# A change to a kernel

A Trainium2 kernel in raw Bass. Each change is traced through the code before it is run; then its result is given, and at the end why.

## The inputs

From the reference program:

~~~python
kernel_name = 'mk_flamingo_gated_d2_seqx_r8_1de002'
~~~

The reference program's inputs, by name, type and shape:

~~~text
x: float32 [32, 64, 512]
ctx_4096: float32 [32, 64, 512]
g_xattn: float32 [2]
g_ffn: float32 [2]
L0_xattn_Wq: float32 [512, 64]
L0_xattn_Wk: float32 [512, 64]
L0_xattn_Wv: float32 [512, 64]
L0_xattn_Wo: float32 [64, 512]
L0_xattn_bo: float32 [64]
L0_xattn_g: float32 [1, 64, 1]
L0_ffn_W_res: float32 [16, 512]
L0_ffn_W_pre: float32 [4, 512]
L0_ffn_W_post: float32 [4, 512]
L0_ffn_H_res_base: float32 [4, 4]
L0_ffn_H_pre_base: float32 [4]
L0_ffn_H_post_base: float32 [4]
L0_ffn_gate: float32 [1]
L0_ffn_W_branch: float32 [128, 128]
L1_ffn_gate_w: float32 [16, 512]
L1_ffn_bias: float32 [16]
L1_ffn_Wg: float32 [16, 256, 512]
L1_ffn_Wu: float32 [16, 256, 512]
L1_ffn_Wd: float32 [16, 512, 256]
L1_ffn_Sg: float32 [256, 512]
L1_ffn_Su: float32 [256, 512]
L1_ffn_Sd: float32 [512, 256]
~~~

## The kernel

This version passes the check below. Parts that the changes do not touch are left out, as marked.

~~~python
from contextlib import ExitStack
import concourse.bass as bass
from concourse import mybir
class Count:
    def __init__(self, engine, semaphore):
        self.engine, self.semaphore = engine, semaphore
        self.value, self.index, self.per_turn = 0, 0, 0
    def loop(self, index, per_turn):
        self.index, self.per_turn, self.first = index, per_turn, self.value
    def done(self, turns):
        assert self.value == self.first + self.per_turn, (self.value - self.first, self.per_turn)
        self.value = self.first + turns * self.per_turn
        self.index, self.per_turn = 0, 0
    def mark(self, instruction):
        instruction.then_inc(self.semaphore, 1)
        self.value += 1
        return self.value
    def wait(self, mark=None):
        value = self.value if mark is None else mark
        self.engine.wait_ge(self.semaphore, self.index * self.per_turn + value if self.per_turn else value)
    def link(self, instruction):
        self.mark(instruction)
        self.wait()
def flamingo_program(nc, x, ctx_kv, wq, wk, wv, wo, bo, rms_gain, gates, w24, base24, sig_gate, w_branch,
                     gate_w, bias, wgu, wd, consts, out, stop=None):
    f32, f32r, i32 = mybir.dt.float32, mybir.dt.float32r, mybir.dt.int32
    ALU, ACT, AX = mybir.AluOpType, mybir.ActivationFunctionType, mybir.AxisListType.X
    ROWS, N = x.shape
    P = 128
    T = ROWS // P
    C = 64
    HD = wq.shape[1]
    HC = HD // P
    NC = N // P
    HEADS = 8
    D = HD // HEADS
    SCALE = D ** -0.5
    DH1 = 8
    G1 = C // DH1
    S = 4
# ... lines 41 to 50 left out
    with ctx:
        def sb(name, shape, dt=f32):
            return ctx.enter_context(nc.sbuf_tensor(name, shape, dt))
        def sem(name):
            return ctx.enter_context(nc.semaphore(name))
        x_all = sb("x_all", [P, T, N])
# ... lines 57 to 63 left out
        ident, kv_mask, batch_of = cst[:, 0:P], cst[:, P:2 * P], cst[:, 2 * P:2 * P + 2]
        gts = sb("gts", [P, 4])
        tanh_g = sb("tanh_g", [P, 4])
        bo_sb = sb("bo_sb", [P, 1])
        rg_sb = sb("rg_sb", [P, 1])
        gain0 = sb("gain0", [P, 1])
        w24_sb = sb("w24_sb", [P, NC, 24])
        b24_sb = sb("b24_sb", [P, 24])
        sg_sb = sb("sg_sb", [P, 1])
        sgt = sb("sgt", [P, 4])
        wb_sb = sb("wb_sb", [P, P])
        gw_sb = sb("gw_sb", [P, NC, E])
        gwh = sb("gwh", [P, NC, E], f32r)
        gwl = sb("gwl", [P, NC, E], f32r)
        bias_sb = sb("bias_sb", [P, E])
# ... lines 79 to 85 stand in the diff
        dve_own = sem("dve_own")
        o_stored = sem("o_stored")
        s_tanh = sem("s_tanh")
        s_mt = sem("s_mt")
        s_mtc = sem("s_mtc")
        sctx_ready = sem("sctx_ready")
# ... lines 92 to 94 left out
        ek_ready = sem("ek_ready")
        tk_done = sem("tk_done")
        evk = sem("evk")
        qp_done = sem("qp_done")
        qsub_done = sem("qsub_done")
        eq_ready = sem("eq_ready")
        rq_ready = sem("rq_ready")
        p_ready = sem("p_ready")
        tq_done = sem("tq_done")
        evq = sem("evq")
        ctx_high = sem("ctx_high")
        y_high = sem("y_high")
        y32_ready = sem("y32_ready")
        g_done = sem("g_done")
        gsb_done = sem("gsb_done")
# ... lines 110 to 115 stand in the diff
        nm1_ready = sem("nm1_ready")
        e1_ready = sem("e1_ready")
        ct_done = sem("ct_done")
        ct_copied = sem("ct_copied")
        e1t_done = sem("e1t_done")
        e1t_copied = sem("e1t_copied")
        kv_done = sem("kv_done")
        kv_copied = sem("kv_copied")
# ... lines 124 to 129 left out
        def at(tensor, t, *rest):
            alone = isinstance(t, int) and len(tensor.shape) > 2
            return tensor[(slice(None), t if alone else bass.ds(t, 1), *rest)]
        def rsqrt(own, v, y, a, b):
            own.link(nc.vector.tensor_scalar(y.bitcast(i32), v.bitcast(i32), 1, None, ALU.logical_shift_right))
            own.link(nc.vector.tensor_scalar(y.bitcast(i32), y.bitcast(i32), -1.0, 1597463007.0, ALU.mult, ALU.add))
            for _ in range(4):
                own.link(nc.vector.tensor_tensor(a, y, y, ALU.mult))
                own.link(nc.vector.tensor_tensor(b, a, v, ALU.mult))
                own.link(nc.vector.tensor_scalar(a, b, -0.5, 1.5, ALU.mult, ALU.add))
                own.link(nc.vector.tensor_tensor(y, y, a, ALU.mult))
        def ln_rstd(own, t0=0, t1=T):
            v, p, q = ln_tmp[:, 0, t0:t1], ln_tmp[:, 1, t0:t1], ln_tmp[:, 1, T + t0:T + t1]
            own.link(nc.vector.tensor_scalar(v, mv[:, t0:t1, 1], LN_EPS, None, ALU.add))
            rsqrt(own, v, rstd[:, t0:t1], p, q)
        O = ExitStack()
        o_all = O.enter_context(nc.sbuf_tensor("o_all", [P, T, N], f32))
        ss = O.enter_context(nc.sbuf_tensor("ss", [P, T, 2 * NC], f32))
        own = Count(nc.vector, dve_own)
        A = ExitStack()
        with A:
            def sa(name, shape, dt=f32):
                return A.enter_context(nc.sbuf_tensor(name, shape, dt))
            ct = sa("ct", [P, 2, N])
            wq32 = sa("wq32", [P, HD])
            wk32 = sa("wk32", [P, HD])
            wqh, wql = sa("wqh", [P, HD], f32r), sa("wql", [P, HD], f32r)
            wkh, wkl = sa("wkh", [P, HD], f32r), sa("wkl", [P, HD], f32r)
            wv_sb = sa("wv_sb", [P, HC, C])
            wo_sb = sa("wo_sb", [P, HC, C])
            mt = sa("mt", [P, HEADS, C])
            y32 = sa("y32", [P, N])
            sctx = sa("sctx", [P, 2, N], f32r)
            sy = sa("sy", [P, 2, N], f32r)
            ctxT = sa("ctxT", [P, 2, NC, P])
            e1 = sa("e1", [P, N])
            e1T = sa("e1T", [P, NC, P])
            nm1 = sa("nm1", [P, 1])
            s1 = sa("s1", [P, 2])
            nmax = sa("nmax", [P, 8])
            sk = sa("sk", [P, 8])
            rsk = sa("rsk", [P, 4])
            ek = sa("ek", [P, 2, N])
            ekT = sa("ekT", [P, 4, NC, P])
            mx = sa("mx", [P, 2, HEADS])
            qs = sa("qs", [P, 2, HD])
            eq = sa("eq", [P, 4, HD])
            sumq = sa("sumq", [P, 4, HEADS])
            rq = sa("rq", [P, 4, HEADS])
            pq_sb = sa("pq_sb", [P, 4, HD])
            pT = sa("pT", [P, 8, HC, P])
# ... lines 181 to 186 stand in the diff
            def tiles(engine, tile, own=None, per_pair=0):
                tile(0, 0)
                tile(1, 1)
                with engine.Fori(1, T // 2 - 1) as u:
                    if own:
                        own.loop(u - 1, per_pair)
# ... lines 193 to 198 left out
            def real(t, s, behind):
                return not isinstance(t, int) or 0 <= 8 * t + s - behind < 8 * T
            with nc.Block() as block:
                @block.sync
                def _(sp):
                    for dst, src in ((cst, consts), (wk32, wk), (wq32, wq), (bo_sb, bo), (rg_sb, rms_gain), (gts, gates),
                                     (b24_sb, base24), (sg_sb, sig_gate), (wb_sb, w_branch), (bias_sb, bias)):
# ... lines 206 to 220 left out
                        refill(2 * u, 0)
                        refill(2 * u + 1, 1)
                NW = 14 * 16
                @block.tensor
                def _(pe):
                    pe.wait_ge(dma_w, NW)
# ... lines 227 to 241 stand in the diff
                    def prep2(t, parity):
                        pe.wait_ge(ct_copied, t + 1)
                        pe.wait_ge(e1_ready, t + 1)
                        for i in range(NC):
                            last = nc.tensor.transpose(pm[:, i * P:(i + 1) * P], e1[:, i * P:(i + 1) * P], ident)
                        last.then_inc(e1t_done, 1)
                    def prep3(t, parity):
                        pe.wait_ge(e1t_copied, t + 1)
                        for i in range(NC):
                            last = nc.tensor.matmul(pm[:, 0:P], e1T[:, i, :], ctxT[:, parity, i, :],
                                                    start=(i == 0), stop=(i == NC - 1))
                        last.then_inc(kv_done, 1)
                    def tile(t, parity):
# ... lines 255 to 267 stand in the diff
                                nc.tensor.matmul(pq[s % 2][:, :], sy[:, b, c * P:(c + 1) * P], wqh[:, :],
                                                 start=True, stop=False)
                                nc.tensor.matmul(pq[s % 2][:, :], sy[:, b, c * P:(c + 1) * P], wql[:, :],
                                                 start=False, stop=True).then_inc(qp_done, 1)
                                pe.wait_ge(sctx_ready, j + 1)
                                at_least(pe, ek_ready, g)
                                nc.tensor.matmul(pk[:, :], wkh[:, c * P:(c + 1) * P], sctx[:, b, :],
# ... lines 275 to 311 stand in the diff
                                                            ctxT[:, tp, i, C * bb:C * bb + C],
# ... lines 313 to 325 stand in the diff
                    prep2(0, 0)
                    prep3(0, 0)
                    tiles(nc.tensor, tile)
                @block.scalar
                def _(act):
                    act.wait_ge(dma_w, NW)
# ... lines 332 to 338 stand in the diff
                        if not isinstance(t, int) or t > 0:
                            at_least(act, g_done, 8 * t - 8)
                        nc.scalar.activation(ctxT[:, parity, :, :], pm[:, :].rearrange("p (i c) -> p i c", c=P),
                                             ACT.Copy).then_inc(ct_copied, 1)
                        act.wait_ge(nm1_ready, t + 1)
                        at_least(act, e1t_done, t)
                        nc.scalar.activation(e1[:, :], ct[:, parity, :], ACT.Exp, bias=nm1[:, :],
                                             accum_out=s1[:, 0:1]).then_inc(e1_ready, 1)
                    def prep2(t, parity):
                        act.wait_ge(e1t_done, t + 1)
                        at_least(act, kv_done, t)
                        nc.scalar.activation(e1T[:, :, :], pm[:, :].rearrange("p (i c) -> p i c", c=P),
                                             ACT.Copy).then_inc(e1t_copied, 1)
                    def high(source, parts, b, ready):
                        r = slice(C * b, C * b + C)
                        nc.scalar.activation(parts[r, b, :], source[r, :], ACT.Copy).then_inc(ready, 1)
                    def high_parts(t, parity, b):
                        at_least(act, kp_done, 8 * t + 4 * b - 4)
                        high(ct[:, parity, :], sctx, b, ctx_high)
                        act.wait_ge(y32_ready, t + 1)
                        at_least(act, qp_done, 8 * t + 4 * b - 4)
                        high(y32, sy, b, y_high)
                    def tile(t, parity):
# ... lines 362 to 404 stand in the diff
                    prep2(0, 0)
                    tiles(nc.scalar, tile)
                @block.gpsimd
# ... lines 408 to 418 stand in the diff
                                                        ALU.mult).then_inc(p_ready, 1)
                    tiles(nc.gpsimd, tile)
                @block.vector
                def _(dve):
                    dve.wait_ge(dma_w, NW)
                    for w, hi, lo in ((wk32, wkh, wkl), (wq32, wqh, wql)):
                        own.link(nc.vector.tensor_copy(hi[:, :], w[:, :]))
                        own.mark(nc.vector.tensor_tensor(lo[:, :], w[:, :], hi[:, :].bitcast(f32), ALU.subtract))
                    own.link(nc.vector.tensor_copy(gwh[:, :, :], gw_sb[:, :, :]))
                    own.mark(nc.vector.tensor_tensor(gwl[:, :, :], gw_sb[:, :, :], gwh[:, :, :].bitcast(f32), ALU.subtract))
                    dve.wait_ge(s_tanh, 1)
                    own.link(nc.vector.tensor_scalar(gain0[:, :], rg_sb[:, :], tanh_g[:, 0:1], float(C) ** 0.5,
# ... lines 431 to 438 left out
                    def low(source, parts, b, ready):
                        r, q = slice(C * b, C * b + C), slice(C * (1 - b), C * (1 - b) + C)
                        nc.vector.tensor_tensor(parts[q, b, :], source[r, :], parts[r, b, :].bitcast(f32),
                                                ALU.subtract).then_inc(ready, 1)
# ... lines 443 to 448 left out
                    def prep(t, parity):
                        dve.wait_ge(ctx_loaded[parity], 16 * (t // 2 + 1) if isinstance(t, int) else 8 * (t - parity) + 16)
                        at_least(dve, e1_ready, t)
                        nc.vector.tensor_reduce(nm1[:, :], ct[:, parity, :], AX, ALU.max, negate=True).then_inc(nm1_ready, 1)
                        at_least(dve, sy_ready, 2 * t)
                        nc.vector.tensor_scalar(y32[:, :], at(x_all, t), at(mv, t, slice(0, 1)), at(rstd, t),
                                                ALU.subtract, ALU.mult).then_inc(y32_ready, 1)
                    def prep_kv(t):
                        dve.wait_ge(kv_done, t + 1)
                        dve.wait_ge(e1_ready, t + 1)
                        own.link(nc.vector.reciprocal(s1[:, 1:2], s1[:, 0:1]))
                        nc.vector.scalar_tensor_tensor(out=at(kv1_all, t), in0=pm[:, 0:P], scalar=s1[:, 1:2], in1=kv_mask,
                                                       op0=ALU.mult, op1=ALU.mult).then_inc(kv_copied, 1)
                    def tile(t, parity):
                        for s in range(8):
                            b, c = s // 4, s % 4
                            g, j = 8 * t + s, 2 * t + b
                            k = (s - 1) % 4
                            if real(t, s, 0):
                                dve.wait_ge(kp_done, g + 1)
                                nc.vector.tensor_reduce(nmax[:, s:s + 1], pk[:, :], AX, ALU.max,
                                                        negate=True).then_inc(kmax_ready, 1)
# ... lines 471 to 492 stand in the diff
                                at_least(dve, o_done, 4 * j - 8)
                                for half in range(2):
# ... lines 495 to 522 stand in the diff
                            if isinstance(t, int) and t == 0 and s == 6:
                                ln_rstd(own, 4, T)
                    prep(0, 0)
                    low_ctx(0, 0, 0)
                    low_y(0, 0)
                    prep_kv(0)
                    tiles(nc.vector, tile, own, 42)
        def at_least(engine, semaphore, value):
            if not isinstance(value, int) or value > 0:
                engine.wait_ge(semaphore, value)
        def turns(engine, n, body, own=None, per_turn=0):
# ... lines 534 to 540 left out
        def row_stats(own, t, place):
            nc.vector.sem_inc(waits_over)
            own.link(nc.vector.bn_stats(stats[:, place, :], at(x_all, t)))
            nc.vector.sem_inc(waits_over)
            own.link(nc.vector.bn_aggr(moments[:, place, :], stats[:, place, :]))
            own.mark(nc.vector.tensor_scalar(at(mv, t), moments[:, place, :], 1.0, None, ALU.mult))
        def dump(where):
            if stop == where:
                with nc.Block() as block2:
                    @block2.sync
                    def _(sp):
                        if where == "A":
                            sp.dma_start(out.rearrange("(t p) n -> p t n", p=P), o_all[:, :, :]).then_inc(out_stored, 16)
# ... lines 554 to 566 left out
        r_all = O.enter_context(nc.sbuf_tensor("r_all", [P, T, 2 * NC], f32))
        rt = O.enter_context(nc.sbuf_tensor("rt", [P, 2, 2 * NC, C], f32))
        scaled = O.enter_context(nc.sbuf_tensor("scaled", [P, 2, N], f32))
# ... lines 570 to 573 left out
        with nc.Block() as block:
            @block.scalar
            def _(act):
                act.wait_ge(norm_ready, 1)
                def step(t, parity, reuse):
                    if reuse:
                        act.wait_ge(spread, t - 1)
                    nc.scalar.activation(rt[:, parity, :, :],
                                         r_all[:, t if isinstance(t, int) else bass.ds(t, 1), :].rearrange(
                                             "p a k -> p (a k)" if not isinstance(t, int) else "p k -> p k")
                                         .unsqueeze(2).broadcast_to([P, 2 * NC, C]), ACT.Copy).then_inc(rt_ready, 1)
# ... lines 585 to 590 left out
            def _(pe):
                def step(t, parity, reuse):
# ... lines 593 to 595 left out
                    for i in range(NC):
                        last = nc.tensor.matmul(psum[parity][:, i * P:(i + 1) * P],
                                                rt[:, parity, 2 * i:2 * i + 2, :].rearrange("p b c -> p (b c)"),
                                                ident, start=True, stop=True)
# ... lines 600 to 606 left out
            def _(dve):
                flat, rflat = ss[:, :, :].rearrange("p t k -> p (t k)"), r_all[:, :, :].rearrange("p t k -> p (t k)")
# ... lines 609 to 611 left out
                def pair(u):
                    for parity in range(2):
                        t = 2 * u + parity
                        dve.wait_ge(spread, t + 1)
                        nc.vector.tensor_tensor(scaled[:, parity, :], at(o_all, t), psum[parity][:, :],
                                                ALU.mult).then_inc(x_normed, 1)
                        dve.wait_ge(x_normed, t + 1)
                        own.link(nc.vector.scalar_tensor_tensor(out=at(x_all, t), in0=scaled[:, parity, :],
                                                                scalar=gain0[:, :], in1=at(x_all, t),
                                                                op0=ALU.mult, op1=ALU.add))
                        row_stats(own, t, parity)
                turns(nc.vector, T // 2, pair, own, 8)
                own.wait()
# ... lines 625 to 637 left out
        with ExitStack() as R:
            y4 = R.enter_context(nc.sbuf_tensor("y4", [P, GROUP, N], f32))
            yT = R.enter_context(nc.sbuf_tensor("yT", [P, GROUP, NC, P], f32))
            y_ready, y_turned, yT_ready, lg_done, lg_copied = (
                sem(n) for n in ("y_ready", "y_turned", "yT_ready", "lg_done", "lg_copied"))
            with nc.Block() as block:
                @block.vector
                def _(dve):
                    def group(u):
                        at_least(dve, y_turned, GROUP * u)
                        for i in range(GROUP):
                            t = GROUP * u + i
                            nc.vector.tensor_scalar(y4[:, i, :], at(x_all, t), at(mv, t, slice(0, 1)), at(rstd, t),
                                                    ALU.subtract, ALU.mult).then_inc(y_ready, 1)
# ... lines 652 to 655 left out
                    own.link(nc.vector.tensor_scalar(v, ms, RMS_EPS, None, ALU.add))
# ... lines 657 to 663 left out
                def _(pe):
                    def group(u):
# ... lines 666 to 672 left out
                        def logits(i):
# ... lines 674 to 683 left out
                def _(act):
                    def group(u):
                        def copy(i):
# ... lines 687 to 689 left out
                            nc.scalar.activation(yT[:, i, :, :].rearrange("p c n -> p (c n)"), psum[i][:, :],
                                                 ACT.Copy).then_inc(yT_ready, 1)
                        def logits(i):
                            at_least(act, lg_done, GROUP * u + i + 1)
                            nc.scalar.activation(at(lg, GROUP * u + i), psum[4 + i][:, 0:24],
                                                 ACT.Copy).then_inc(lg_copied, 1)
# ... lines 696 to 700 left out
        with ExitStack() as R:
            def rb(name, shape):
                return R.enter_context(nc.sbuf_tensor(name, shape, f32))
# ... lines 704 to 721 left out
            with nc.Block() as block:
# ... lines 723 to 743 left out
                def _(dve):
                    V = nc.vector
                    def ask(instruction, wait=True):
                        instruction.then_inc(to_act, 1)
                        calls.value += 1
                        if wait:
                            calls.wait()
# ... lines 751 to 761 left out
                    with V.Fori(0, (ITERS - 1) // BLOCK) as k:
# ... lines 763 to 774 left out
                        ask(V.tensor_copy(cb[:, 0:1], csum[:, 0:1]), wait=False)
# ... lines 776 to 801 left out
        with ExitStack() as R:
# ... lines 803 to 806 left out
            with nc.Block() as block:
                @block.tensor
                def _(pe):
                    with nc.tensor.Fori(0, T // 2) as u:
                        for i in range(2):
                            t = 2 * u + i
                            at_least(pe, xp_ready, t + 1)
                            nc.tensor.transpose(psum[i][:, 0:P], xp[:, i, :], ident).then_inc(xp_turned, 1)
# ... lines 815 to 818 left out
                def _(act):
                    with nc.scalar.Fori(0, T // 2) as u:
                        for i in range(2):
                            at_least(act, xp_turned, 2 * u + i + 1)
                            nc.scalar.activation(xpT[:, i, :], psum[i][:, 0:P], ACT.Copy).then_inc(xpT_ready, 1)
                @block.vector
                def _(dve):
                    V = nc.vector
                    with V.Fori(0, T // 2) as u:
                        own.loop(u, 2 * (1 + S - 1 + S * S + S + 3))
                        for i in range(2):
# ... lines 830 to 847 left out
                            for j in range(S):
                                for k in range(S):
                                    if j:
                                        own.wait(marks[k])
# ... lines 852 to 855 left out
                            for k in range(S):
                                own.wait(marks[k])
# ... lines 858 to 860 left out
                            own.wait()
                            row_stats(own, t, i)
                        own.done(T // 2)
                    own.wait()
# ... lines 865 to 868 left out
        with ExitStack() as R:
            def rc(name, shape):
                return R.enter_context(nc.sbuf_tensor(name, shape, f32))
# ... lines 872 to 881 left out
            with nc.Block() as block:
# ... lines 883 to 909 left out
                def _(act):
                    def group(u):
                        b = GROUP * u
                        def exps(i):
# ... lines 914 to 916 left out
                            nc.scalar.activation(e4[:, i, :], q4[:, i, :], ACT.Exp).then_inc(exp_rdy, 1)
                        def copy(i):
# ... lines 919 to 921 left out
                            nc.scalar.activation(qT[:, i, :], psum[2 + i % 2][:, :], ACT.Copy).then_inc(qT_rdy, 1)
# ... lines 923 to 925 left out
                def _(pool):
                    def group(u):
                        b = GROUP * u
                        def probs(i):
# ... lines 930 to 932 left out
                            nc.gpsimd.tensor_copy(kvf[:, i, :], at(kv1_all, b + i)).then_inc(kvf_rdy, 1)
# ... lines 934 to 941 left out
                def _(dve):
                    V = nc.vector
                    def group(u):
                        b = GROUP * u
                        def norm(i):
                            if i == 0:
                                at_least(dve, y_trn, b)
                            V.tensor_scalar(y4[:, i, :], at(x_all, b + i), at(mv, b + i, slice(0, 1)), at(rstd, b + i),
                                            ALU.subtract, ALU.mult).then_inc(y_rdy, 1)
                        def shift(i):
# ... lines 952 to 955 left out
                            V.tensor_tensor(grouped(q4[:, i, :]), grouped(psum[i % 2][:, :]), spread_g(mx4[:, i, :]),
                                            ALU.subtract).then_inc(sub_rdy, 1)
                        def sums_(i):
# ... lines 959 to 962 left out
                            V.reciprocal(rc4[:, i, :], su4[:, i, :]).then_inc(rcp_rdy, 1)
                        def update(i):
                            at_least(dve, o_rdy, b + i + 1)
                            V.scalar_tensor_tensor(out=at(x_all, b + i), in0=psum[4 + i % 2][:, :],
                                                   scalar=tanh_g[:, 1:2], in1=at(x_all, b + i),
                                                   op0=ALU.mult, op1=ALU.add).then_inc(x_rdy, 1)
# ... lines 969 to 972 left out
                    own.wait()
# ... lines 974 to 979 left out
        with ExitStack() as R:
            def rd(name, shape):
                return R.enter_context(nc.sbuf_tensor(name, shape, f32))
# ... lines 983 to 991 left out
            with nc.Block() as block:
                @block.vector
                def _(dve):
                    V = nc.vector
                    def group(u):
                        b = GROUP * u
                        def norm(i):
                            if i == 0:
                                at_least(dve, y_trn, b)
                            V.tensor_scalar(y4[:, i, :], at(x_all, b + i), at(mv, b + i, slice(0, 1)), at(rstd, b + i),
                                            ALU.subtract, ALU.mult).then_inc(y_rdy, 1)
                        def low(i):
                            at_least(dve, hi_rdy, b + i + 1)
                            cols = bass.ds((b + i) * P, P)
                            V.tensor_tensor(xl[:, :, cols], psum[i][:, :].rearrange("p (c n) -> p c n", n=P),
                                            xh[:, :, cols].bitcast(f32), ALU.subtract).then_inc(lo_rdy, 1)
                        staggered(((norm, 0), (low, 1)))
                        at_least(dve, sco_rdy, u + 1)
                        V.tensor_copy(sc[:, bass.ds(b, GROUP), :],
                                      psum[5][:, 0:GROUP * E].rearrange("p (t e) -> p t e", e=E)).then_inc(sco_cp, 1)
# ... lines 1012 to 1025 left out
                    own.wait()
# ... lines 1027 to 1030 left out
                    own.wait()
# ... lines 1032 to 1041 left out
                def _(act):
                    def group(u):
                        b = GROUP * u
                        for i in range(GROUP):
                            at_least(act, y_trn, b + i + 1)
                            nc.scalar.activation(xh[:, :, bass.ds((b + i) * P, P)],
                                                 psum[i][:, :].rearrange("p (c n) -> p c n", n=P),
                                                 ACT.Copy).then_inc(hi_rdy, 1)
                        at_least(act, gate_rdy, u + 1)
                        nc.scalar.activation(s16[:, :], psum[4][0:E, :], ACT.Copy).then_inc(gate_cp, 1)
# ... lines 1052 to 1054 left out
                    nc.scalar.activation(flat_sc, flat_sc, ACT.Exp, scale=-1.0).then_inc(exp_ans, 1)
# ... lines 1056 to 1083 left out
        with ExitStack() as R:
# ... lines 1085 to 1105 left out
            with nc.Block() as block:
# ... lines 1107 to 1123 left out
                def _(pool):
                    def split(n, parity):
# ... lines 1126 to 1130 left out
                        nc.gpsimd.tensor_tensor(wl[parity][:, :], w32[:, :], wh[parity][:, :].bitcast(f32),
                                                ALU.subtract).then_inc(w_split, 1)
# ... lines 1133 to 1179 left out
                def _(act):
                    def expert(n, parity, carry):
                        for tb in range(TB):
                            for ic in range(IC):
# ... lines 1184 to 1186 left out
                                nc.scalar.activation(sg2[:, ic, :], psum[2 * ic][:, :], ACT.Silu).then_inc(silu_done, 1)
                    all_experts(nc.scalar, expert)
                @block.vector
                def _(dve):
                    V = nc.vector
                    def hidden(n, tb, ic):
# ... lines 1193 to 1199 left out
                        V.tensor_tensor(zl[:, tb % 2, ic, :], z32[:, ic, :], zh[:, tb % 2, ic, :].bitcast(f32),
                                        ALU.subtract).then_inc(z_ready, 1)
                    def add(n, tb):
                        for tt in range(4):
                            t = 4 * tb + tt
                            dve.wait_ge(down_done, 4 * (TB * n + tb) + tt + 1)
                            V.scalar_tensor_tensor(out=x_all[:, t, :], in0=psum[4 + tt][:, :],
                                                   scalar=at(cw, n, slice(t, t + 1)), in1=x_all[:, t, :],
                                                   op0=ALU.mult, op1=ALU.add).then_inc(acc_done, 1)
# ... lines 1209 to 1218 left out
def kernel(x, ctx_4096, g_xattn, g_ffn, L0_xattn_Wq, L0_xattn_Wk, L0_xattn_Wv, L0_xattn_Wo, L0_xattn_bo, L0_xattn_g,
# ... lines 1220 to 1231 left out
    B, C, N = x.shape
    H = L1_ffn_Sg.shape[1]
    I = L1_ffn_Sg.shape[0]
    E = L1_ffn_Wg.shape[0]
    P = 128
# ... lines 1237 to 1274 left out
~~~

## The check

Each version is built for the chip and then run in the instruction-level simulator with its race detector on. The run must end, and the outputs must be finite and agree with the reference within bounds. A version can fail by a data race, a semaphore race, a deadlock, NaN or inf, wrong values, a read of memory that it has not written, or a refusal by the build. The simulator fills memory that was never written with NaN and refuses most reads of bytes that still belong to an earlier tile.

## Change 1, to the kernel above

~~~diff
--- before.py
+++ after.py
@@ -79,7 +79,7 @@
         lg = sb("lg", [P, T, 24])
         cw = sb("cw", [P, E + 1, T])
         psum = [ctx.enter_context(nc.psum_tensor(f"bank{i}", [P, 512], f32)) for i in range(8)]
-        pk, pq, trk, trq, pg, po, pm = psum[0], psum[1:3], *psum[3:8]
+        pk, pq, tr, pg, po, pm = psum[0], psum[1:3], psum[3], psum[4], psum[5:7], psum[7]
         dma_w = sem("dma_w")
         dma_x = [sem(f"dma_x{i}") for i in range(4)]
         ctx_loaded = [sem(f"ctx_loaded{i}") for i in range(2)]
@@ -110,6 +110,10 @@
         a_done = sem("a_done")
         at_done = sem("at_done")
         o_done = sem("o_done")
+        ot_ready = sem("ot_ready")
+        o_turned = sem("o_turned")
+        half_summed = sem("half_summed")
+        quarters_ready = sem("quarters_ready")
         sq_ready = sem("sq_ready")
         ssq_done = sem("ssq_done")
         ss_copied = sem("ss_copied")
@@ -181,6 +185,9 @@
             g_sb = sa("g_sb", [P, HD])
             aT = sa("aT", [P, 2, HC, C])
             sq = sa("sq", [P, N])
+            oT = sa("oT", [P, N])
+            halves = sa("halves", [P, HEADS, D // 2])
+            quarters = sa("quarters", [P, 2, HEADS, D // 4])
             def at_least(engine, semaphore, value):
                 if not isinstance(value, int) or value > 0:
                     engine.wait_ge(semaphore, value)
@@ -227,15 +234,15 @@
                     for half in range(2):
                         for h in range(HEADS):
                             r = D * (h % 2)
-                            last = nc.tensor.matmul((pk, trk)[h % 2][C * half:C * half + C, C * (h // 2):C * (h // 2) + C],
+                            last = nc.tensor.matmul((pk, tr)[h % 2][C * half:C * half + C, C * (h // 2):C * (h // 2) + C],
                                                     wv_sb[r:r + D, h // 2, :], wo_sb[r:r + D, h // 2, :],
                                                     start=True, stop=True)
                     last.then_inc(s_mt, 1)
                     pe.wait_ge(s_mtc, 2)
                     def prep(t, parity):
                         pe.wait_ge(ctx_loaded[parity], 16 * (t // 2 + 1) if isinstance(t, int) else 8 * (t - parity) + 16)
+                        at_least(pe, at_done, 2 * t - 1 + (0 if isinstance(t, int) and t == 0 else -1))
                         at_least(pe, kv_copied, t)
-                        at_least(pe, ss_copied, t - 2)
                         for i in range(NC):
                             last = nc.tensor.transpose(pm[:, i * P:(i + 1) * P], ct[:, parity, i * P:(i + 1) * P], ident)
                         last.then_inc(ct_done, 1)
@@ -255,13 +262,13 @@
                         for s in range(8):
                             b, c = s // 4, s % 4
                             g, j = 8 * t + s, 2 * t + b
-                            if c == 2 and real(t, s, 6):
-                                r = slice(C * (1 - b), C * (1 - b) + C)
-                                at_least(pe, gsb_done, j)
-                                for h in range(HC):
-                                    last = nc.tensor.matmul(pg[:, h * P:(h + 1) * P], g_sb[r, h * P:(h + 1) * P],
-                                                            mt[r, 2 * h:2 * h + 2, :], start=True, stop=True)
-                                last.then_inc(a_done, 1)
+                            if real(t, s, 1):
+                                at_least(pe, ek_ready, g)
+                                at_least(pe, evq, g - 3)
+                                for i in range(NC):
+                                    last = nc.tensor.transpose(tr[:, i * P:(i + 1) * P],
+                                                               ek[:, (s - 1) % 2, i * P:(i + 1) * P], ident)
+                                last.then_inc(tk_done, 1)
                             if real(t, s, 0):
                                 pe.wait_ge(sy_ready, j + 1)
                                 at_least(pe, qsub_done, g - 1)
@@ -275,37 +282,29 @@
                                                  start=True, stop=False)
                                 nc.tensor.matmul(pk[:, :], wkl[:, c * P:(c + 1) * P], sctx[:, b, :],
                                                  start=False, stop=True).then_inc(kp_done, 1)
-                            if real(t, s, 1):
-                                at_least(pe, ek_ready, g)
-                                at_least(pe, evk, g - 1)
-                                for i in range(NC):
-                                    last = nc.tensor.transpose(trk[:, i * P:(i + 1) * P],
-                                                               ek[:, (s - 1) % 2, i * P:(i + 1) * P], ident)
-                                last.then_inc(tk_done, 1)
                             if real(t, s, 3):
                                 at_least(pe, p_ready, g - 2)
+                                at_least(pe, evk, g if not isinstance(t, int) else min(g, 8 * T))
                                 at_least(pe, evq, g - 3)
                                 for h in range(HC):
-                                    last = nc.tensor.transpose(trq[:, h * P:(h + 1) * P],
+                                    last = nc.tensor.transpose(tr[:, h * P:(h + 1) * P],
                                                                pq_sb[:, (s - 3) % 4, h * P:(h + 1) * P], ident)
                                 last.then_inc(tq_done, 1)
-                            if real(t, s, 7):
-                                bb, i = (s - 7) % 8 // 4, (s - 7) % 4
-                                jj = 2 * t + bb - (2 if s < 7 else 0)
-                                at_least(pe, at_done, jj + 1)
-                                at_least(pe, evq, g - 6)
-                                if s == 7:
-                                    at_least(pe, sq_ready, t)
+                            if real(t, s, 8):
+                                at_least(pe, at_done, j - 1)
+                                at_least(pe, evq, g - 7)
+                                if s == 0:
+                                    at_least(pe, ss_copied, t - 2)
                                 for h in range(HC):
-                                    last = nc.tensor.matmul(po[C * bb:C * bb + C, i * P:(i + 1) * P],
-                                                            aT[:, bb, h, :], pT[:, (s - 7) % 8, h, :],
+                                    last = nc.tensor.matmul(po[1 - parity][:, c * P + C * b:c * P + C * b + C],
+                                                            pT[:, s, h, :], aT[:, b, h, :],
                                                             start=(h == 0), stop=(h == HC - 1))
                                 last.then_inc(o_done, 1)
                             if real(t, s, 2):
                                 bb, h = (s - 2) % 8 // 4, (s - 2) % 4
                                 at_least(pe, evk, g - 1)
                                 if h == 0:
-                                    at_least(pe, at_done, 2 * t + bb)
+                                    at_least(pe, gsb_done, j - 1)
                                 tp = parity if s > 1 else 1 - parity
                                 for i in range(NC):
                                     last = nc.tensor.matmul(pg[C * bb:C * bb + C, h * P:(h + 1) * P],
@@ -313,13 +312,27 @@
                                                             ekT[:, (s - 2) % 4, i, :],
                                                             start=(i == 0), stop=(i == NC - 1))
                                 last.then_inc(g_done, 1)
-                            if s in (4, 5, 6) and real(t, 0, -8):
-                                (prep, prep2, prep3)[s - 4](t + 1, 1 - parity)
-                            if s == 2 and real(t, 0, 16):
+                            if c == 2 and real(t, s, 6):
+                                r = slice(C * (1 - b), C * (1 - b) + C)
+                                at_least(pe, gsb_done, j)
+                                at_least(pe, at_done, j - 1)
+                                at_least(pe, kv_copied, t + 1 + b if not isinstance(t, int) else min(t + 1 + b, T))
+                                for h in range(HC):
+                                    last = nc.tensor.matmul(pm[:, h * P:(h + 1) * P], g_sb[r, h * P:(h + 1) * P],
+                                                            mt[r, 2 * h:2 * h + 2, :], start=True, stop=True)
+                                last.then_inc(a_done, 1)
+                            if s in (3, 4, 5) and real(t, 0, -8):
+                                (prep, prep2, prep3)[s - 3](t + 1, 1 - parity)
+                            if s == 1 and real(t, 0, 16):
+                                at_least(pe, ot_ready, t - 1)
+                                for i in range(NC):
+                                    last = nc.tensor.transpose(po[parity][:, i * P:(i + 1) * P],
+                                                               oT[:, i * P:(i + 1) * P], ident)
+                                last.then_inc(o_turned, 1)
+                            if s == 3 and real(t, 0, 16):
                                 at_least(pe, sq_ready, t - 1)
-                                at_least(pe, ss_copied, t - 2)
                                 for i in range(NC):
-                                    last = nc.tensor.matmul(pm[:, P + 2 * i:P + 2 * i + 2], sq[:, i * P:(i + 1) * P],
+                                    last = nc.tensor.matmul(po[parity][:, 2 * i:2 * i + 2], sq[:, i * P:(i + 1) * P],
                                                             batch_of, start=True, stop=True)
                                 last.then_inc(ssq_done, 1)
                     prep(0, 0)
@@ -332,7 +345,7 @@
                     nc.scalar.activation(tanh_g[:, :], gts[:, :], ACT.Tanh).then_inc(s_tanh, 1)
                     act.wait_ge(s_mt, 1)
                     for i in range(2):
-                        nc.scalar.activation(mt[:, i:HEADS:2, :], (pk, trk)[i][:, 0:HEADS // 2 * C].rearrange(
+                        nc.scalar.activation(mt[:, i:HEADS:2, :], (pk, tr)[i][:, 0:HEADS // 2 * C].rearrange(
                             "p (h c) -> p h c", c=C), ACT.Copy, scale=SCALE).then_inc(s_mtc, 1)
                     def prep(t, parity):
                         act.wait_ge(ct_done, t + 1)
@@ -362,43 +375,47 @@
                         for s in range(8):
                             b, c = s // 4, s % 4
                             g, j = 8 * t + s, 2 * t + b
-                            if s == 7 and real(t, 0, 8):
-                                at_least(act, o_done, 8 * t)
-                                nc.scalar.activation(at(o_all, t - 1), po[:, :], ACT.Identity,
-                                                     bias=bo_sb[:, :]).then_inc(o_stored, 1)
-                                at_least(act, ssq_done, t - 1)
-                                nc.scalar.activation(sq[:, :], po[:, :], ACT.Square,
-                                                     bias=bo_sb[:, :]).then_inc(sq_ready, 1)
+                            if real(t, s, 1):
+                                at_least(act, tk_done, g)
+                                at_least(act, g_done, g - 4)
+                                nc.scalar.activation(ekT[:, (s - 1) % 4, :, :], tr[:, :].rearrange(
+                                    "p (i c) -> p i c", c=P), ACT.Copy).then_inc(evk, 1)
                             if real(t, s, 0):
                                 act.wait_ge(kmax_ready, g + 1)
                                 at_least(act, tk_done, g - 1)
                                 nc.scalar.activation(ek[:, s % 2, :], pk[:, :], ACT.Exp, bias=nmax[:, s:s + 1],
                                                      accum_out=sk[:, s:s + 1]).then_inc(ek_ready, 1)
-                            if c == 1 and real(t, s, 5):
+                            if real(t, s, 3):
+                                at_least(act, tq_done, g - 2)
+                                at_least(act, o_done, g - 10)
+                                nc.scalar.activation(pT[:, (s - 3) % 8, :, :], tr[:, :].rearrange(
+                                    "p (h c) -> p h c", c=P), ACT.Copy).then_inc(evq, 1)
+                            if real(t, s, 0):
+                                act.wait_ge(qsub_done, g + 1)
+                                at_least(act, p_ready, g - 3)
+                                nc.scalar.activation(eq[:, s % 4, :], qs[:, s % 2, :], ACT.Exp).then_inc(eq_ready, 1)
+                            if c == 2 and real(t, s, 6):
                                 r = slice(C * (1 - b), C * (1 - b) + C)
                                 at_least(act, g_done, 4 * j)
                                 at_least(act, a_done, j - 1)
                                 nc.scalar.activation(g_sb[r, :], pg[r, :], ACT.Copy).then_inc(gsb_done, 1)
-                            if real(t, s, 1):
-                                at_least(act, tk_done, g)
-                                at_least(act, g_done, g - 4)
-                                nc.scalar.activation(ekT[:, (s - 1) % 4, :, :], trk[:, :].rearrange(
-                                    "p (i c) -> p i c", c=P), ACT.Copy).then_inc(evk, 1)
-                            if real(t, s, 0):
-                                act.wait_ge(qsub_done, g + 1)
-                                at_least(act, p_ready, g - 3)
-                                nc.scalar.activation(eq[:, s % 4, :], qs[:, s % 2, :], ACT.Exp).then_inc(eq_ready, 1)
-                            if real(t, s, 3):
-                                at_least(act, tq_done, g - 2)
-                                at_least(act, o_done, g - 10)
-                                nc.scalar.activation(pT[:, (s - 3) % 8, :, :], trq[:, :].rearrange(
-                                    "p (h c) -> p h c", c=P), ACT.Copy).then_inc(evq, 1)
-                            if s == 0 and real(t, s, 0):
+                            if real(t, 0, 16):
+                                if s == 0:
+                                    at_least(act, o_done, 8 * t - 8)
+                                    nc.scalar.activation(oT[:, :], po[parity][:, :], ACT.Copy).then_inc(ot_ready, 1)
+                                if s == 2:
+                                    at_least(act, o_turned, t - 1)
+                                    nc.scalar.activation(at(o_all, t - 2), po[parity][:, :], ACT.Identity,
+                                                         bias=bo_sb[:, :]).then_inc(o_stored, 1)
+                                    at_least(act, ssq_done, t - 2)
+                                    nc.scalar.activation(sq[:, :], po[parity][:, :], ACT.Square,
+                                                         bias=bo_sb[:, :]).then_inc(sq_ready, 1)
+                            if s == 0 and real(t, 0, 0):
                                 high_parts(t, parity, 1)
+                            if s == 3 and real(t, 0, -8):
+                                prep(t + 1, 1 - parity)
                             if s == 4 and real(t, 0, -8):
-                                prep(t + 1, 1 - parity)
                                 high_parts(t + 1, 1 - parity, 0)
-                            if s == 5 and real(t, 0, -8):
                                 prep2(t + 1, 1 - parity)
                     prep(0, 0)
                     high_parts(0, 0, 0)
@@ -408,11 +425,21 @@
                 def _(pool):
                     def tile(t, parity):
                         for s in range(8):
+                            g = 8 * t + s
                             if real(t, s, 1):
-                                g = 8 * t + s
-                                k = (s - 1) % 4
-                                at_least(pool, rq_ready, g)
-                                at_least(pool, tq_done, g - 4)
+                                e = eq[:, (s - 1) % 4, :].rearrange("p (h d) -> p h d", d=D)
+                                at_least(pool, eq_ready, g)
+                                at_least(pool, quarters_ready, g - 1)
+                                nc.gpsimd.tensor_tensor(halves[:, :, :], e[:, :, 0:D // 2], e[:, :, D // 2:D],
+                                                        ALU.add).then_inc(half_summed, 1)
+                                at_least(pool, half_summed, g)
+                                at_least(pool, rq_ready, g - 2)
+                                nc.gpsimd.tensor_tensor(quarters[:, (s - 1) % 2, :, :], halves[:, :, 0:D // 4],
+                                                        halves[:, :, D // 4:D // 2], ALU.add).then_inc(quarters_ready, 1)
+                            if real(t, s, 2):
+                                k = (s - 2) % 4
+                                at_least(pool, rq_ready, g - 1)
+                                at_least(pool, tq_done, g - 5)
                                 nc.gpsimd.tensor_tensor(pq_sb[:, k, :].rearrange("p (h d) -> p h d", d=D),
                                                         eq[:, k, :].rearrange("p (h d) -> p h d", d=D),
                                                         rq[:, k, :].unsqueeze(2).broadcast_to([P, HEADS, D]),
@@ -471,22 +498,7 @@
                                 dve.wait_ge(qp_done, g + 1)
                                 logits = pq[s % 2][:, :].rearrange("p (h d) -> p h d", d=D)
                                 maxima = own.mark(nc.vector.tensor_reduce(mx[:, s % 2, :], logits, AX, ALU.max))
-                            if real(t, s, 1):
-                                at_least(dve, eq_ready, g)
-                                at_least(dve, rq_ready, g - 4)
-                                summed = own.mark(nc.vector.reduce_sum(
-                                    sumq[:, k, :], eq[:, k, :].rearrange("p (h d) -> p h d", d=D), axis=AX))
-                            if real(t, s, 0):
-                                own.wait(maxima)
-                                at_least(dve, eq_ready, g - 1)
-                                nc.vector.tensor_tensor(qs[:, s % 2, :].rearrange("p (h d) -> p h d", d=D), logits,
-                                                        mx[:, s % 2, :].unsqueeze(2).broadcast_to([P, HEADS, D]),
-                                                        ALU.subtract).then_inc(qsub_done, 1)
-                            if real(t, s, 1):
-                                own.wait(summed)
-                                at_least(dve, p_ready, g - 4)
-                                nc.vector.reciprocal(rq[:, k, :], sumq[:, k, :]).then_inc(rq_ready, 1)
-                            if c == 2 and real(t, s, 6):
+                            if c == 3 and real(t, s, 7):
                                 at_least(dve, a_done, j)
                                 at_least(dve, ek_ready, 4 * j)
                                 own.link(nc.vector.reciprocal(rsk[:, :], sk[:, 4 * (1 - b):4 * (1 - b) + 4]))
@@ -495,28 +507,38 @@
                                     r = slice(C * half, C * half + C)
                                     last = nc.vector.tensor_tensor(
                                         aT[r, 1 - b, :, :],
-                                        pg[r, :].rearrange("p (h o) -> p h o", o=P)[:, :, C * half:C * half + C],
+                                        pm[r, :].rearrange("p (h o) -> p h o", o=P)[:, :, C * half:C * half + C],
                                         rsk[r, :].unsqueeze(2).broadcast_to([C, HC, C]), ALU.mult)
                                     if half == 0:
                                         own.mark(last)
                                 last.then_inc(at_done, 1)
+                            if real(t, s, 0):
+                                own.wait(maxima)
+                                at_least(dve, eq_ready, g - 1)
+                                nc.vector.tensor_tensor(qs[:, s % 2, :].rearrange("p (h d) -> p h d", d=D), logits,
+                                                        mx[:, s % 2, :].unsqueeze(2).broadcast_to([P, HEADS, D]),
+                                                        ALU.subtract).then_inc(qsub_done, 1)
+                            if real(t, s, 1):
+                                at_least(dve, quarters_ready, g)
+                                own.link(nc.vector.reduce_sum(sumq[:, k, :], quarters[:, (s - 1) % 2, :, :], axis=AX))
+                                at_least(dve, p_ready, g - 4)
+                                nc.vector.reciprocal(rq[:, k, :], sumq[:, k, :]).then_inc(rq_ready, 1)
                             if real(t, 0, 0):
                                 if s == 1:
                                     low_ctx(t, parity, 1)
                                 if s == 2:
                                     low_y(t, 1)
                             if real(t, 0, -8):
-                                if s == 4:
+                                if s == 3:
                                     prep(t + 1, 1 - parity)
                                 if s == 5:
                                     low_ctx(t + 1, 1 - parity, 0)
+                                    prep_kv(t + 1)
                                 if s == 6:
                                     low_y(t + 1, 0)
-                                if s == 7:
-                                    prep_kv(t + 1)
-                            if s == 3 and real(t, 0, 16):
+                            if s == 4 and real(t, 0, 16):
                                 at_least(dve, ssq_done, t - 1)
-                                nc.vector.tensor_copy(at(ss, t - 2), pm[:, P:P + 2 * NC]).then_inc(ss_copied, 1)
+                                nc.vector.tensor_copy(at(ss, t - 2), po[parity][:, 0:2 * NC]).then_inc(ss_copied, 1)
                             if isinstance(t, int) and t == 0 and s < 6:
                                 tile_stats(4 + 2 * s)
                                 tile_stats(5 + 2 * s)
~~~

### Trace

1. Hunks in order.
- Banks: `tr` = 3 replaces `trk`/`trq`, `pg` = 4, `po` = 5 and 6, `pm` = 7.
- New semaphores: `ot_ready`, `o_turned`, `half_summed`, `quarters_ready`.
- New SBUF: `oT`, `halves`, `quarters`.
- PE start-up: `mt` products go to `pk`/`tr`; `prep` gets an `at_done` wait and loses `ss_copied`.
- PE tile: K transposes move first and share `tr` with the P transposes. O has operands swapped and lag 8. A goes to `pm`. `prep`/`prep2`/`prep3` run at s=3,4,5; `o_turned` is new; ssq goes to `po[parity]`.
- ACT: reordered, with `oT`, then `o_all` and `sq`.
- Pool: halves and quarters; the product lags by 2.
- DVE: reduction over quarters; `aT` at c==3 from `pm`; `prep` at s=3, `prep_kv` at s=5, `ss` copy at s=4.

2. Space. With N=HD=512 and D=64, `oT` takes 2048 bytes, `halves` 8·32·4=1024 and `quarters` 2·8·16·4=1024. Growth is 4 KiB per partition. PSUM still has the same eight banks. Small growth, no sum needed.

3. Does `tr` lose data between its two users? Step g: the K transpose of item g-1 waits `evq >= g-3`. The previous P transpose, at step g-1, was item g-4, whose copy is count g-3. The P transpose then waits `evk >= g`, the copy of this step's K transpose. At g=3 this is evk 3, with K transposes at s=1,2,3. At a middle g=20, evk 20 and evq 17. In the drain `min(g, 8 * T)` caps at 8T, the number of copies. Start-up use is closed by `pe.wait_ge(s_mtc, 2)`. Each overwrite follows its read.

4. Can PE and ACT block each other over `tr`? ACT step g runs evk (`tk_done >= g`, first on PE's step), ek exp (`kmax_ready >= g+1`, after PE's K matmul), pT (`tq_done >= g-2`), then eq (`qsub_done >= g+1`). PE's order is tk, Q/K, tq. PE's `p_ready >= g-2` needs Pool's product of item g-3 at Pool step g-1, which needs `rq_ready >= g-2` from DVE step g-2. DVE step g-2 needs `quarters_ready >= g-2`, made from eq item g-3. All lie in earlier steps, so there is no cycle.

5. Pool rings. `halves` is rewritten after `quarters_ready >= g-1`, and read after `half_summed >= g`. `quarters[(s-1) % 2]` last held item g-3; `rq_ready >= g-2` covers its reader. `pq_sb` slot (s-2)%4 last held item g-6, and `tq_done >= g-5` covers it. ACT rewrites `eq` slot s%4 after `p_ready >= g-3`, the product of item g-4, which follows that item's half sum. For g=8: counts 7, 8, 6, 3, 5 in that order.

6. The removed `rq_ready, g - 4` guarded `sumq`. DVE now waits `quarters_ready >= g`, and Pool made that count after `rq_ready >= g-2`, which is stronger. `rq[:, k]` keeps `p_ready >= g-4`. `own.link` puts a wait between reduction and reciprocal, needed since the Trainium skill's VectorE page says the drain does not make such a read safe.

7. `own` counts: per tile 8 maxima, 8 sums, two reciprocals, two half marks and one in `prep_kv`: 21, so 42 per pair, as the call says. `maxima` holds an explicit mark, so the `aT` marks in between are harmless.

8. Who shares `pm`? Tile t=2: A at s=2 (group 3) waits gsb_done 4, at_done 3, kv_copied 3. DVE reads it at s=3, making at_done 4. `prep(3)` on PE at s=3 waits 2·3-2=4 and kv_copied 3. `prep2(3)` waits `ct_copied` and `e1_ready`; `prep3` waits `e1t_copied`. DVE `prep_kv(3)` at s=5 gives kv_copied 4, and A at s=6 waits t+1+b=4. For t=1 the prep wait is 0, and no A has run. In the drain min(T+1, T)=T. Ordered throughout, with the producers printed before the waits.

9. Prep chain for a cycle: PE s=3 ends with ct_done; ACT s=3 copies and exponentiates after DVE `prep` at s=3; PE s=4 transposes e1; ACT s=4 `prep2`; PE s=5 `prep3`; DVE s=5. ACT's `high_parts` at s=4 needs y32 from DVE s=3. DVE `prep` needs `sy_ready >= 2t+2`, from `low_y(t,1)` at s=2. Each wait points backwards. `ctxT` is replaced after g_done 8t, which PE reaches at step 8t+1.

10. O values: `pT[:, s, h, :]` stationary gives 128 token rows, `aT[:, b, h, :]` gives 64 columns at c·128+64b. Transposing each 128-column chunk gives partition 64b+channel and column token, the old layout. Item g-8 has slot s; `evq >= g-7` and `at_done >= j-1` cover group j-2. `pT` is rewritten under `o_done >= g-10`, item g-11. `aT` slot 1-b is rewritten at `o_done >= 4j-8`, group j-3. Starts clear bits only, and one O group is open at a time.

11. `po` life: tile t-1 writes `po[1-(1-parity)]` = `po[parity]`. Tile t: ACT s=0 waits o_done 8t-8 and fills `oT`; PE s=1 waits ot_ready t-1 and overwrites; ACT s=2 waits o_turned t-1 and reads twice. PE s=3 waits sq_ready t-1 and writes eight columns; DVE s=4 copies, giving ss_copied t-1. Tile t+1's O waits ss_copied (t+1)-2 = t-1. `oT` and `sq` are free by o_turned and `ssq_done >= t-2`. For t=2 the counts are 8,1,1,1,1; for t=T+1 they are 8T and then T. Left-out lines choose the drain calls and their parity.

12. Is `pg` touched by two engines at c==2? ACT copies half 1-b after g_done 4j, while G for group j may already write half b under gsb_done j-1. Same bank 4, and nothing orders them. The halves are partitions 0–63 and 64–127, disjoint quadrants. The Trainium skill's PSUM page says different quadrants of one bank may be accessed together, and that a start clears only the written quadrants. The half being rewritten was copied at gsb_done j-1, since group j-2 holds it. It closes if the detector follows quadrants.

13. Row tiles: A contracts 64 partitions into `pm`; neighbours in `pm` wait for a reader in between. The `mt` products alternate between `pk` and `tr` by row half, so different row tiles stay in different banks. GpSimd's new operands are all SBUF.

14. Drain: A reaches t=T, s=2; `aT` reaches t=T, s=3, giving at_done 2T, which O at t=T, s=4 awaits (j-1=2T). O ends at 8T. G's `gsb_done` wait occurs only at h==0, j<2T.

15. No fault appears. The riskiest new access is the unordered G write beside the `g_sb` copy in bank 4, closed by `r = slice(C * (1 - b), ...)` against `pg[C * bb:C * bb + C, ...]`; next is `po` reuse, closed by `ss_copied, t - 2`. The forecast is a pass, with the remaining risk a bank conflict report.

Verdict before the run: it passes the check (chance of passing: 86 in 100).

### Result

The version passed the check.

## Why change 1 passed

A near version failed with a data race:

~~~text
PsumBankConflict: PSUM bank conflict (core 0): PE WRITE(bank3) and the earlier Activation READ(bank3) both use PSUM bank 3, partitions 0-31, and nothing orders them: the earlier instruction is Activation instruction #21 and engine PE is only synchronized with Activation instructions through #20.
Prior Instruction I-2081 : ACT Activation wait:S[tq_done]>=1 out=[dt.float32@pT_set:[[4096, 128], [1, 512]]] in=[dt.float32@bank3_set:[[512, 128], [1, 512]], 0, 1, 0] func=ActivationFunctionType.Copy  update:S[evq]++1
[cut]
~~~

From that version to this one:

~~~diff
--- before.py
+++ after.py
@@ -265,5 +265,5 @@
                             if real(t, s, 1):
                                 at_least(pe, ek_ready, g)
-                                at_least(pe, evq, g - 4)
+                                at_least(pe, evq, g - 3)
                                 for i in range(NC):
                                     last = nc.tensor.transpose(tr[:, i * P:(i + 1) * P],
~~~

Bank 3, `tr`, now takes both the K transposes and the P transposes, so each PE write must follow ACT's copy of the previous contents. At step g the K transpose of item g-1 overwrites the P transpose of item g-4, issued at step g-1, and ACT's `pT` copy of it is `evq` count g-3. The new line `at_least(pe, evq, g - 3)` waits for exactly that. The later P transpose waits `evk` up to g, so the two users alternate.

The near version had `g - 4`. At g=4 that is 0, so `at_least` emits no wait. `ek_ready >= 4` does not help: ACT issues the exp into `ek` before the `pT` copy in step 3. The message shows this copy, with `wait:S[tq_done]>=1`, reading bank3 and bringing `evq` to its first count as Activation #21, while PE is synchronized only through #20. The message does not print the PE instruction. It is likely the K transpose at g=4. The same `evq, g - 3` on the P transpose comes later in the step and cannot guard the earlier write.

The deciding rule is the message's: two engines using one bank and partitions need an order. The PSUM page states the same rule per bank and quadrant.

The trace in hindsight. The forecast was right. Step 3 decided it: it matched item g-4 to count g-3, the margin that the near version lacks by one. Step 15 ranked the `g_sb` copy beside the G write in bank 4 as riskiest; the near run shows that the `tr` handover was at least as tight. The doubt in step 12, whether the detector follows quadrants, is settled by the pass for this checker, and the message's "partitions 0-31" agrees; the chip was not run. Step 11 rested on left-out lines for the drain calls and their parity; the pass settles their result only in the simulator.

To carry over. When two transpose streams are merged into one PSUM bank, check for each write that its wait count covers the other stream's latest copy-out, at the first step where the write overwrites the other stream's contents, and that the wait stands before the write on that queue.
